# A change to a kernel

A Trainium2 kernel in raw Bass. Each change is traced through the code before it is run; then its result is given, and at the end why.

## The inputs

From the reference program:

~~~python
kernel_name = 'mk_prb_d1_jaxref_r8_77c25b'
~~~

The reference program's inputs, by name, type and shape:

~~~text
L0_attn_source: float32 [32, 256, 128]
L0_attn_Wq: float32 [16, 128, 64]
L0_attn_bq: float32 [16, 64]
L0_attn_Wk: float32 [16, 128, 64]
L0_attn_bk: float32 [16, 64]
L0_attn_Wv: float32 [16, 128, 64]
L0_attn_bv: float32 [16, 64]
L0_attn_Wc: float32 [1024, 128]
L0_attn_bc: float32 [128]
L0_ffn_gate_w: float32 [8, 128]
L0_ffn_gate_b: float32 [8]
L0_ffn_w1: float32 [8, 256, 128]
L0_ffn_b1: float32 [8, 256]
L0_ffn_w3: float32 [8, 256, 128]
L0_ffn_b3: float32 [8, 256]
L0_ffn_w2: float32 [8, 128, 128]
L0_ffn_b2: float32 [8, 128]
L0_ffn_sw1: float32 [256, 128]
L0_ffn_sb1: float32 [256]
L0_ffn_sw3: float32 [256, 128]
L0_ffn_sb3: float32 [256]
L0_ffn_sw2: float32 [128, 128]
L0_ffn_sb2: float32 [128]
~~~

## The kernel

This version passes the check below. Parts that the changes do not touch are left out, as marked.

~~~python
from contextlib import ExitStack
import numpy as np
import concourse.bass as bass
from concourse import mybir
ALU = mybir.AluOpType
ACT = mybir.ActivationFunctionType
AX = mybir.AxisListType
F32 = mybir.dt.float32
F32R = mybir.dt.float32r
I32 = mybir.dt.int32
U32 = mybir.dt.uint32
P = 128
H, DK = 16, 64
PAIRS = H // 2
DS = 4
E = 8
NE = E + 1
LIMIT = 7.0
ALPHA = 1.702
EPS = 1e-5
MASKED = -1e30
GROUP = 4
XS = 3
HALVES = 2
FIRST_R, END_R = 7, 31
D_PER_SEQ = DS - 1
class Duo:
    def __init__(self, k, end):
        self.b, self.d = divmod(k, DS)
        there = 0 <= k < DS * end
        self.shared = there and self.d == 0
        self.routed = there and self.d > 0 and FIRST_R <= self.b < END_R
        self.there = self.shared or self.routed
        if self.there:
            self.n = self.b + D_PER_SEQ * min(max(self.b - FIRST_R, 0), END_R - FIRST_R) + self.d
        if self.routed:
            self.r = D_PER_SEQ * (self.b - FIRST_R) + self.d - 1
def seq_added_at(k, end):
    if k == DS * (end - 1) + 2:
        return end - 2
    return k // DS - 2 if k % DS == 0 and 0 <= k // DS - 2 < end - 2 else None
def duo_added_at(k, end):
    u = Duo(k - 3 if k >= DS * (END_R - 1) + 4 else k - 4, end)
    return u if u.routed else None
def order_of_adds(end):
    of_tile, of_seq, n = {}, {}, 0
    for k in range(DS * end + 3):
        b = seq_added_at(k, end)
        if b is not None:
# ... lines 50 to 57 left out
def build(nc, source, Wq, bq, Wk, bk, Wv, bv, Wc, bc, gate_w, gate_b, w1, b1, w3, b3, w2, b2,
          sw1, sb1, sw3, sb3, sw2, sb2, out):
    B, L, D = source.shape
    assert D == P and L == 2 * P
    KT = L // P
    TILES = B * KT
    TOKENS = TILES * P
    GROUPS = TILES // GROUP
    HT = TILES // HALVES
    RT = 2 * HT + E
    RD = RT // 2
    assert RD * HALVES == D_PER_SEQ * (END_R - FIRST_R)
    SCALE = float(DK) ** -0.5
    QCOLS = [L - P * kt for kt in range(KT)]
    QOFF = [sum(QCOLS[:kt]) for kt in range(KT)]
    SW = sum(QCOLS)
    HALF_SEQS = B // HALVES
    LAST = DS * B
    STATS_FIRST = 3
    STATS_PARTS = [slice(0, 2 * GROUP * STATS_FIRST), slice(2 * GROUP * STATS_FIRST, TILES)]
    SMALL, CONSTS = 4, 9
    ROW = P - 1
    RT_CHOSEN, RT_COUNTED, RT_FIRST, RT_STEPS = 21, 37, 43, 52
# ... lines 81 to 84 left out
    xnT_dram = nc.dram_tensor("xnT_dram", (B, P, 2 * L), F32).ap()
    xn_dram = nc.dram_tensor("xn_dram", (TOKENS + P, P), F32).ap()
    sum_dram = nc.dram_tensor("sum_dram", (TOKENS + P, P), F32).ap()
    slots_dram = [nc.dram_tensor(f"slots_dram{h}", (P * RT, 2), I32).ap() for h in range(HALVES)]
    ctx = ExitStack()
    with ctx:
        def sb(name, shape, dt=F32):
            return ctx.enter_context(nc.sbuf_tensor(name, shape, dt))
        def ps(name):
            return ctx.enter_context(nc.psum_tensor(name, [P, 512], F32))
        def sem(name):
            return ctx.enter_context(nc.semaphore(name))
# ... lines 97 to 99 left out
        before = sb("before", [P, P], F32R)
# ... lines 101 to 103 left out
        w13 = [sb(f"w13{part}", [P, NE * 4 * P], F32R) for part in range(2)]
        w2T = sb("w2T", [P, NE * P])
        wc = sb("wc", [P, PAIRS, P])
        gateT = sb("gateT", [P, 2, E], F32R)
# ... lines 108 to 165 left out
        act_a = sb("act_a", [P, 2, 2, P])
        aT = sb("aT", [P, 2, 2, P])
        yu = sb("yu", [P, 3, 2, P])
        p_qk, p_v, p_sa, p_sb, p_sk, p_o, p_acc, p_h = [ps(n) for n in
            ("p_qk", "p_v", "p_sa", "p_sb", "p_sk", "p_o", "p_acc", "p_h")]
        p_s = [p_sa, p_sb]
        zeroed = sem("zeroed")
# ... lines 173 to 233 left out
        v_scaled = sem("v_scaled")
        av_done = sem("av_done")
        heads_ready = sem("heads_ready")
        wc_done = sem("wc_done")
        y_ready = sem("y_ready")
        added = sem("added")
        xu_in = [sem(f"xu_in{i}") for i in range(2)]
# ... lines 241 to 264 left out
        def at(table, k, first=0):
            return table.index(k) + first if k in table else None
        def group_at(k):
            return at(group_turns, k, 1)
        def gates_before(k):
            return 1 + sum(t + 1 < k for t in group_turns)
        def summed_at(k):
            late = group_at(k - 2) if k % DS == 1 else None
            now = group_at(k - 1) if k % DS else None
            return [g for g in (late, now) if g is not None]
        def w13_before(k):
            return 1 + sum(t < k for t in w13_turns)
        def w2_before(k):
            return 1 + sum(t < k for t in w2_turns)
        def duo(k):
            return Duo(k, B)
        def units_to(k):
            return 2 * sum(duo(x).there for x in range(k + 1))
        def scatters_at(h, k):
            if h == 0:
                return (4 if k in group_turns else 6 if k < 26 else 8) if 15 <= k <= 26 else 0
            return (3, 1, 2, 1)[k % DS] if k >= DS * FIRST_R + 1 else 0
        def w13_raw(e):
            return raw[:, 3 if e == E else 2 + e % 2, 0:4 * P].rearrange("p (w u d) -> p w u d", w=2, u=2)
        w2_raw = raw[:, 0, :].rearrange("p (e f) -> p e f", e=E)
        sw2_raw, gate_raw = raw_first[:, 0, :], raw_first[0:E, 1, :]
        def stats_at(k):
            return STATS_FIRST + k if 0 <= k < GROUPS // 2 - STATS_FIRST else None
        score_parts = [[(0, 0, 0), (1, 0, 0)], [(0, 1, 0), (1, 1, 0)], [(0, 0, 1), (0, 1, 1)], [(1, 0, 1), (1, 1, 1)]]
        def weight_of_tile(t):
            return slots[:, t, 1:2].bitcast(F32)
        def normalise(eng, g):
            eng.wait_ge(rstd_done, 2 if g < 2 * STATS_FIRST else 4)
            eng.wait_ge(xg_in[g % 2], 16 * (g // 2 + 1))
            eng.memset(xg[:, g % 2, :, ROW:P], 1.0)
            for t in range(GROUP):
                n = g * GROUP + t
                ins = eng.tensor_scalar(xg[:, g % 2, t, 0:ROW], xg[:, g % 2, t, 0:ROW], moments[:, n, 0:1], rstd[:, n:n + 1],
                                        ALU.add, ALU.mult)
            ins.then_inc(xn_done[g > 0], 1)
        qkv_banks = [(p_qk, p_v), (p_o, p_acc), (p_qk, p_v)]
        block = ctx.enter_context(nc.Block())
        @block.sync
        def _(sp):
            def load_x(g):
                sp.dma_start(xg[:, g % 2], x_rows[g * GROUP * P:(g + 1) * GROUP * P].rearrange("(t p) d -> p t d", p=P)).then_inc(xg_in[g % 2], 16)
# ... lines 311 to 319 left out
            def load_w13(e):
                for w, (routed, shared) in enumerate(((w1, sw1), (w3, sw3))):
                    src = routed[e] if e < E else shared
                    sp.dma_start(w13_raw(e)[:, w], src.rearrange("(u p) d -> p u d", p=P)).then_inc(raw_13_in[1 if e == E else e % 2], 16)
# ... lines 324 to 338 left out
            def store_xn(g):
                sp.wait_ge(xn_done[g > 0], max(g, 1))
                sp.dma_start(xn_dram[g * GROUP * P:(g + 1) * GROUP * P].rearrange("(t p) d -> p t d", p=P), xg[:, g % 2]).then_inc(xn_stored[g % 2], 16)
            def store_xnT(g):
                sp.wait_ge(xnT_lo, g + 1)
                for part in range(2):
                    n = GROUP // KT
                    dst = xnT_dram[g * n:(g + 1) * n].rearrange("s p (a l) -> p s a l", a=2)[:, :, part]
                    sp.dma_start(dst, xnT[part][:, g % 2].bitcast(F32).rearrange("p (s l) -> p s l", l=L)).then_inc(xnT_stored[g % 2], 16)
            def load_seq(b, par):
                sp.dma_start(xT[par][:, :, :].bitcast(F32).rearrange("p a l -> p (a l)"),
                             xnT_dram[b:b + 1].rearrange("s p n -> (s p) n")).then_inc(xT_in[par], 16)
            def copy_out(lo, hi):
                def rows(t):
                    return t[lo:hi].rearrange("(a r) d -> a (r d)", a=P)
                sp.dma_start(rows(out_rows), rows(sum_dram)).then_inc(out_stored, 16)
            def load_slots(h):
                sp.wait_ge(scattered[h], 16 * 2 * HT)
                sp.dma_start(slots[:, h * RT:(h + 1) * RT, :].rearrange("p j c -> p (j c)"),
                             slots_dram[h].rearrange("(p j) c -> p (j c)", p=P)).then_inc(slots_in[h], 16)
# ... lines 359 to 365 left out
            def init_sum(k):
                lo, hi = k * TOKENS // 4, (k + 1) * TOKENS // 4
                sp.dma_start(sum_dram[lo:hi].rearrange("(a r) d -> a (r d)", a=P), x_rows[lo:hi].rearrange("(a r) d -> a (r d)", a=P)).then_inc(sum_init, 16)
            def dstep(k):
                b, d = divmod(k, DS)
                g = group_at(k)
                if g is not None:
                    if g + 1 < GROUPS:
                        sp.wait_ge(xnT_done, g)
                        sp.wait_ge(xn_stored[(g - 1) % 2], 16 * ((g - 1) // 2 + 1))
                        load_x(g + 1)
                    store_xn(g)
                g = group_at(k - 1)
                if g is not None:
                    store_xnT(g)
                if k in range(3, 7):
                    init_sum(k - 3)
                e = at(w13_turns, k)
                if e is not None and e + 2 < E:
                    sp.wait_ge(wT_done, e + 2)
                    load_w13(e + 2)
                if k == DS * FIRST_R - 8:
                    sp.dma_start(b2_all[:, :], b2.rearrange("e (a d) -> a (e d)", a=1).to_broadcast([P, E * P])).then_inc(bias_in, 16)
                if k == DS * FIRST_R - 2:
                    load_slots(0)
                if k == DS * (FIRST_R + 10):
                    load_slots(1)
                if k == DS * (HALF_SEQS + 4):
                    need = max(adds_of_tile[RD - 1, 1], adds_of_seq[HALF_SEQS - 1]) + 1
                    sp.wait_ge(added, 16 * need)
                    copy_out(0, TOKENS // HALVES)
                if d == DS - 1 and b + 2 < B:
                    sp.wait_ge(v_proj, k + 1)
                    g = (b + 2) // (GROUP // KT)
                    sp.wait_ge(xnT_stored[g % 2], 32 * (g // 2 + 1))
                    load_seq(b + 2, b % 2)
            for k in range(LAST):
                dstep(k)
            sp.wait_ge(added, 16 * adds)
            sp.dma_start(last_sum[:, :, :], sum_dram[END_R * L:TOKENS].rearrange("(t p) d -> p t d", p=P)).then_inc(last_in, 16)
            copy_out(TOKENS // HALVES, END_R * L)
            sp.wait_ge(y_ready, B)
            sp.dma_start(out_rows[END_R * L:TOKENS].rearrange("(t p) d -> p t d", p=P), yout[(B - 1) % 2][:, :, :]).then_inc(out_stored, 16)
            sp.wait_ge(out_stored, 48)
        @block.gpsimd
        def _(pool):
# ... lines 412 to 428 left out
            pool.iota(tile_no[:, :], [[1, RT]], base=0, channel_multiplier=0,
                      allow_small_or_imprecise_dtypes=True).then_inc(consts, 1)
            empty = slots[:, 0:RT, :]
            pool.iota(empty[:, :, 0], [[0, RT]], base=TOKENS, channel_multiplier=1).then_inc(consts, 1)
# ... lines 433 to 463 left out
            def gather(u, i):
                t = 2 * u.r + i
                if t % RT == 0:
                    pool.wait_ge(slots_in[t // RT], 16)
                if u.r >= 2 and i == 0:
                    pool.wait_ge(xuT_done, u.r - 1)
                pool.indirect_dma_start(out=xu[:, u.r % 2, i, :], out_offset=None, in_=xn_dram[:, :],
                                        in_offset=bass.IndirectOffsetOnAxis(ap=slots[:, t, 0:1].bitcast(U32), axis=0)).then_inc(xu_in[u.r % 2], 16)
            def before_add(n):
                if n == 0:
                    pool.wait_ge(sum_init, 16 * 6)
                else:
                    pool.wait_ge(added, 16 * n)
            def add_tile(u, i):
                pool.wait_ge(yu_ready, 2 * u.r + i + 1)
                before_add(adds_of_tile[u.r, i])
                pool.indirect_dma_start(out=sum_dram[:, :], out_offset=bass.IndirectOffsetOnAxis(ap=slots[:, 2 * u.r + i, 0:1].bitcast(U32), axis=0),
                                        in_=yu[:, u.r % 3, i, :], in_offset=None, compute_op=ALU.add).then_inc(added, 16)
            def add_seq(b):
                pool.wait_ge(y_ready, b + 1)
                before_add(adds_of_seq[b])
                pool.dma_start(sum_dram[b * L:(b + 1) * L].rearrange("(t p) d -> p t d", p=P), yout[b % 2][:, :, :],
                               accum_op=ALU.add).then_inc(added, 16)
            def dstep(k):
                g = group_at(k)
                if g is not None:
                    normalise(pool, g)
                e = at(w13_turns, k + 1)
                if e:
                    fix_w13(e)
                if seq_added_at(k, B) is not None:
                    add_seq(seq_added_at(k, B))
                for i in range(2):
                    if duo(k + 2).routed:
                        gather(duo(k + 2), i)
                    if i == 1:
                        scatter_slots(1, k, 0, min(1, scatters_at(1, k)))
                    if duo_added_at(k, B):
                        add_tile(duo_added_at(k, B), i)
                scatter_slots(1, k, 1, scatters_at(1, k))
                scatter_slots(0, k, 0, scatters_at(0, k))
            for k in range(LAST + 3):
                dstep(k)
        @block.scalar
        def _(act):
            def load_stats(g):
                if g >= XS:
                    act.wait_ge(stats_done, g - XS + 1)
                act.dma_start(xs[:, g % XS], x_rows[g * 2 * GROUP * P:(g + 1) * 2 * GROUP * P].rearrange("(t p) d -> p t d", p=P)).then_inc(xs_in[g % XS], 16)
            def split_w13(e, bank):
                act.wait_ge(wT_done, 1 if e == E else e + 2)
                for w in range(2):
                    ins = act.activation(w13[0][:, (4 * e + 2 * w) * P:(4 * e + 2 * w + 2) * P].rearrange("p (two j) -> p two j", two=2),
                                         bank[:, 2 * P * w:2 * P * (w + 1)].rearrange("p (j two) -> p two j", two=2), ACT.Copy)
                ins.then_inc(wT_hi, 1)
            def halve_w2(e, n, bank, k):
                act.wait_ge(w2T_done, k)
                act.activation(w2T[:, e * P:(e + n) * P], bank[:, 0:n * P], ACT.Copy, scale=0.5).then_inc(w2T_ready, 1)
            def take_root(part):
                act.wait_ge(moments_done, part + 1)
                cols = STATS_PARTS[part]
                act.activation(rstd[:, cols], rstd[:, cols], ACT.Sqrt).then_inc(std_done, 1)
# ... lines 526 to 536 left out
            def split_xnT(g):
                bank = p_h if g else p_sk
                act.wait_ge(xnT_done, g + 1)
                if g >= 2:
                    act.wait_ge(xnT_stored[g % 2], 32 * (g // 2))
                act.activation(xnT[0][:, g % 2, :], bank[:, :], ACT.Copy).then_inc(xnT_hi, 1)
            def qk_evac(k, x):
                if k >= LAST:
                    return
                bank = (p_qk, p_v)[x]
# ... lines 547 to 551 left out
            def exps(k, part):
                if k >= LAST:
                    return
                if part == 0 and k >= 2:
                    act.wait_ge(av_done, k - 1)
                    act.wait_ge(rdenom_done, k - 1)
# ... lines 558 to 564 left out
            def heads_evac(k):
                if not 0 <= k < LAST:
                    return
                act.wait_ge(av_done, k + 1)
                if k >= 2:
                    act.wait_ge(wc_done, k - 1)
                act.activation(headsT[:, k % 2, :], p_o[:, :], ACT.Copy).then_inc(heads_ready, 1)
            def split_xu(u):
                act.wait_ge(xuT_done, u.r + 1)
                act.wait_ge(h_done, 2 * u.n)
                act.activation(xuT[0][:, :, :].rearrange("p i d -> p (i d)"), p_o[:, L:2 * L], ACT.Copy).then_inc(xuT_hi, 1)
            def copy_h3(u, i):
                act.wait_ge(h_done, 2 * u.n + i + 1)
                act.activation(h3[:, i, :], p_h[:, 2 * P:4 * P], ACT.Copy).then_inc(h3_ready, 1)
            def tanh(u):
                act.wait_ge(g_ready, u.n + 1)
                act.activation(th[:, :, :], gmin[:, :, :], ACT.Tanh, scale=ALPHA / 2).then_inc(tanh_done, 1)
            def evac_aT(u, other):
                act.wait_ge(aT_done, u.n + 1)
                if other.routed:
                    act.wait_ge(xuT_done, other.r + 1)
                if u.n >= 2:
                    act.wait_ge(out_done, u.n - 1)
                act.activation(aT[:, u.n % 2].rearrange("p i d -> p (i d)"), p_o[:, 0:L], ACT.Copy).then_inc(aT_ready, 1)
            def weigh(u):
                act.wait_ge(out_done, u.n + 1)
                for i in range(2):
                    if u.r >= 3:
                        act.wait_ge(added, 16 * (adds_of_tile[u.r - 3, i] + 1))
                    act.activation(yu[:, u.r % 3, i, :], p_qk[:, i * P:(i + 1) * P], ACT.Copy, scale=weight_of_tile(2 * u.r + i)).then_inc(y_weighed, 1)
            def dstep(k):
                u = duo(k)
                if duo(k - 3).routed:
                    weigh(duo(k - 3))
                if group_at(k - 1) is not None:
                    split_xnT(group_at(k - 1))
                if u.there:
                    copy_h3(u, 0)
                heads_evac(k - 2)
                qk_evac(k + 1, 0)
                qk_evac(k + 1, 1)
                exps(k, 0)
                if stats_at(k - 1) == GROUPS // 2 - 1:
                    take_root(1)
                exps(k, 1)
                if u.there:
                    copy_h3(u, 1)
                if duo(k - 1).there:
                    evac_aT(duo(k - 1), duo(k + 1))
                if duo(k + 1).routed:
                    split_xu(duo(k + 1))
                if at(w13_turns, k) is not None:
                    split_w13(at(w13_turns, k), p_o)
                if at(w2_turns, k) is not None:
                    halve_w2(4 * at(w2_turns, k), 4, p_o, at(w2_turns, k) + 2)
                exps(k, 2)
                exps(k, 3)
                if u.there:
                    tanh(u)
                g = stats_at(k - 1)
                if g is not None and g + XS < GROUPS // 2:
                    load_stats(g + XS)
                h = at(max_at, k)
                if h is not None:
                    act.wait_ge(gate_sub, h + 1)
                    act.activation(score[:, :, :], score[:, :, :], ACT.Exp).then_inc(gate_exp, 1)
# ... lines 631 to 636 left out
            qk_evac(0, 1)
            for k in range(LAST + 2):
                dstep(k)
        @block.tensor
        def _(pe):
            def three(dst, stat, mov, start, stop, **kw):
                pe.matmul(dst, stat[0], mov[0], start=start, stop=False, **kw)
                pe.matmul(dst, stat[1], mov[0], start=False, stop=False, **kw)
                return pe.matmul(dst, stat[0], mov[1], start=False, stop=stop, **kw)
            def turn_w13(e, bank):
                pe.wait_ge(raw_13_fixed, 1 if e == E else e + 2)
                for w in range(2):
                    for u in range(2):
                        ins = pe.transpose(bank[:, (2 * w + u) * P:(2 * w + u + 1) * P], w13_raw(e)[:, w, u, :], ident[:, :])
                ins.then_inc(wT_done, 1)
            def turn_w2(k):
                pe.wait_ge(raw_w2_in, 16)
                for e in range(4):
                    ins = pe.transpose(p_o[:, e * P:(e + 1) * P], w2_raw[:, 4 * k + e, :], ident[:, :])
                ins.then_inc(w2T_done, 1)
# ... lines 657 to 661 left out
            for i in range(3):
# ... lines 663 to 665 left out
                for k, bank in enumerate(qkv_banks[i]):
                    ins = pe.matmul(bank[:, :], pivot[:, :], raw[:, i, 512 * k:512 * (k + 1)], start=True, stop=True)
                ins.then_inc(qkv_turned, 1)
            turn_w13(E, p_sa)
# ... lines 670 to 672 left out
            pe.transpose(p_h[:, P:P + E], gate_raw, ident[0:E, 0:E]).then_inc(w2T_done, 1)
            def turn_xn(g, k):
                bank = p_h if g else p_sk
                pe.wait_ge(xn_done[g > 0], max(g, 1))
                if g:
                    pe.wait_ge(logits_ready, g)
                    pe.wait_ge(hgl_done, units_to(k))
                for h in range(HALVES):
                    if k > count_at[h]:
                        pe.wait_ge(rt, RT_STEPS * h + RT_COUNTED)
                for t in range(GROUP):
                    ins = pe.transpose(bank[:, t * P:(t + 1) * P], xg[:, g % 2, t, :], ident[:, :])
                ins.then_inc(xnT_done, 1)
            def gate(g, k):
                pe.wait_ge(xnT_lo, g + 1)
                pe.wait_ge(hgl_done, units_to(k))
                for t in range(GROUP):
                    cols = slice(t * P, (t + 1) * P)
                    dst = p_h[:, 2 * t * E:2 * (t + 1) * E]
                    pe.matmul(dst, xnT[0][:, g % 2, cols], gateT[:, :, :].rearrange("p a e -> p (a e)"),
                              start=True, stop=False, skip_group_check=True)
                    ins = pe.matmul(dst[:, 0:E], xnT[1][:, g % 2, cols], gateT[:, 0, :], start=False, stop=True, skip_group_check=True)
                ins.then_inc(gate_done, 1)
            def count_tokens(h, k):
                pe.wait_ge(hgl_done, units_to(k))
                pe.wait_ge(logits_ready, gates_before(k))
                pe.wait_ge(rt, RT_STEPS * h + RT_CHOSEN)
                m = chosen[:, :, :].rearrange("p t e -> p (t e)")
                pe.matmul(p_h[:, 0:HT * E], before[:, :], m, start=True, stop=True, skip_group_check=True)
                pe.matmul(p_h[:, HT * E:2 * HT * E], ones[:, :], m, start=True, stop=True, skip_group_check=True).then_inc(counted, 1)
            def project_qk(k, x):
                if k >= LAST:
                    return
                b, d = divmod(k, DS)
                par = b % 2
                bank = (p_qk, p_v)[x]
                if (d, x) == (0, 0):
                    if b < 2:
                        pe.wait_ge(first_xT, 4)
                    else:
                        pe.wait_ge(xT_in[par], 16 * (b // 2))
                if x == 0:
                    if k >= 1:
                        pe.wait_ge(qk_ready, 2 * k - 1)
                    u = duo(k - 4)
                    if u.routed:
                        pe.wait_ge(y_weighed, 2 * u.r + 2)
                elif k >= 2:
                    pe.wait_ge(v_scaled, k - 1)
                for j in range(2):
                    cols = slice((2 * d + x) * P, (2 * d + x + 1) * P)
                    ins = three(bank[:, j * L:(j + 1) * L], [w[:, j, cols] for w in wqkv],
                                [xT[par][:, part, :] for part in range(2)], start=True, stop=True)
                ins.then_inc(qk_proj, 1)
            def scores(k):
                if k >= LAST:
                    return
                def first_keys(x, hh):
                    rows = slice(DK * hh, DK * (hh + 1))
                    return pe.matmul(p_s[hh][:, x * L:(x + 1) * L], qk[rows, x, 1, 0:P], qk[rows, x, 0, :],
                                     start=True, stop=True, skip_group_check=True)
                def second_keys(x, hh):
                    rows = slice(DK * hh, DK * (hh + 1))
                    return pe.matmul(p_sk[:, (2 * hh + x) * P:(2 * hh + x + 1) * P], qk[rows, x, 1, P:L], qk[rows, x, 0, P:L],
                                     start=True, stop=True, skip_group_check=True)
                pe.wait_ge(qk_ready, 2 * k + 2)
                if k >= 1:
                    pe.wait_ge(masked, 4 * k)
                first_keys(0, 0)
                second_keys(0, 1)
                second_keys(1, 1).then_inc(scores_second, 1)
                first_keys(1, 0).then_inc(scores_first[0], 1)
                first_keys(0, 1)
                pe.wait_ge(scores_second, 2 * k + 1)
                second_keys(0, 0)
                first_keys(1, 1).then_inc(scores_first[1], 1)
                second_keys(1, 0).then_inc(scores_second, 1)
            def project_v(k):
                if k >= LAST:
                    return
                b, d = divmod(k, DS)
                if k + 1 < LAST:
                    pe.wait_ge(qk_ready, 2 * (k + 1) + 2)
                else:
                    pe.wait_ge(v_scaled, k)
                cols = slice(d * 2 * P, (d + 1) * 2 * P)
                for kt in range(KT):
                    dst = p_v[:, kt * 2 * P:(kt + 1) * 2 * P]
                    ins = three(dst, [xT[b % 2][:, part, kt * P:(kt + 1) * P] for part in range(2)],
                                [w[:, 2, cols] for w in wqkv], start=True, stop=True)
                ins.then_inc(v_proj, 1)
            def values(k):
                if not 0 <= k < LAST:
                    return
                pe.wait_ge(v_scaled, k + 1)
                if duo(k).there:
                    pe.wait_ge(aT_ready, duo(k).n + 1)
                if duo(k + 2).routed:
                    pe.wait_ge(xuT_lo, duo(k + 2).r + 1)
                if k + 1 in w13_turns:
                    pe.wait_ge(wT_lo, w13_before(k + 2))
                if k + 1 in w2_turns:
                    pe.wait_ge(w2T_ready, w2_before(k + 2))
                for x in range(2):
                    for kt in range(KT):
                        for hh in range(2):
                            rows = slice(DK * hh, DK * (hh + 1))
                            ins = pe.matmul(p_o[rows, x * L + kt * P:(x + 1) * L], vs[:, k % 2, kt, x * P + DK * hh:x * P + DK * (hh + 1)],
                                            probs[:, k % 2, x, hh, QOFF[kt]:QOFF[kt] + QCOLS[kt]],
                                            start=(kt == 0), stop=(kt == KT - 1), skip_group_check=True)
                ins.then_inc(av_done, 1)
            def out_projection(k):
                if not 0 <= k < LAST:
                    return
                b, d = divmod(k, DS)
                pe.wait_ge(heads_ready, k + 1)
                if d == 0 and b:
                    pe.wait_ge(y_ready, b)
                for x in range(2):
                    for tt in range(KT):
                        ins = pe.matmul(p_acc[:, tt * P:(tt + 1) * P], headsT[:, k % 2, x * L + tt * P:x * L + (tt + 1) * P], wc[:, 2 * d + x, :],
                                        start=(d == 0 and x == 0 and tt == 0), stop=False, skip_group_check=True)
                ins.then_inc(wc_done, 1)
            expert = {}
            def load_experts(u):
                if u.r % RD == 0:
                    pe.wait_ge(rt, RT_STEPS * (u.r // RD + 1))
                for i in range(2):
                    expert[u.r % 3, i] = pe.value_load(tile_expert[0:1, 2 * u.r + i:2 * u.r + i + 1], min_val=0, max_val=E - 1)
            def unit_in(u, i, k):
                if u.n or i:
                    pe.wait_ge(hgl_done, 2 * u.n + i)
                if i == 0 and k <= DS * FIRST_R:
                    pe.wait_ge(logits_ready, gates_before(k))
                    if group_at(k - 1) is not None:
                        pe.wait_ge(xnT_lo, group_at(k - 1) + 1)
                    for h in range(HALVES):
                        if k > count_at[h]:
                            pe.wait_ge(rt, RT_STEPS * h + RT_COUNTED)
                if u.shared:
                    stat = [xT[u.b % 2][:, part, i * P:(i + 1) * P] for part in range(2)]
                    w = [w[:, E * 4 * P:] for w in w13]
                else:
                    pe.wait_ge(xuT_lo, u.r + 1)
                    stat = [xuT[part][:, i, :] for part in range(2)]
                    where = bass.ds(expert[u.r % 3, i] * (4 * P), 4 * P)
                    w = [w[:, where] for w in w13]
                three(p_h[:, :], stat, w, start=True, stop=True).then_inc(h_done, 1)
            def unit_turn(u):
                pe.wait_ge(a_ready, u.n + 1)
                for i in range(2):
                    ins = pe.transpose(p_o[:, i * P:(i + 1) * P], act_a[:, u.n % 2, i, :], ident[:, :])
                ins.then_inc(aT_done, 1)
            def turn_xu(u):
                pe.wait_ge(xu_in[u.r % 2], 32 * (u.r // 2 + 1))
                for i in range(2):
                    ins = pe.transpose(p_o[:, L + i * P:L + (i + 1) * P], xu[:, u.r % 2, i, :], ident[:, :])
                ins.then_inc(xuT_done, 1)
            def unit_out(u, k):
                pe.wait_ge(aT_ready, u.n + 1)
                if u.shared:
                    for i in range(2):
                        ins = pe.matmul(p_acc[:, i * P:(i + 1) * P], aT[:, u.n % 2, i, :], w2T[:, E * P:], start=False, stop=False,
                                        skip_group_check=True)
                    ins.then_inc(out_done, 1)
                    return
                if k + 1 < LAST:
                    pe.wait_ge(qk_ready, 2 * (k + 1) + 1)
                where = [bass.ds(expert[u.r % 3, i] * P, P) for i in range(2)]
                for i in range(2):
                    ins = pe.matmul(p_qk[:, i * P:(i + 1) * P], aT[:, u.n % 2, i, :], w2T[:, where[i]], start=True, stop=True, skip_group_check=True)
                ins.then_inc(out_done, 1)
            def dstep(k):
                u = duo(k)
                if u.routed:
                    load_experts(u)
                scores(k)
                values(k - 2)
                for h in range(HALVES):
                    if k == count_at[h]:
                        count_tokens(h, k)
                if u.there:
                    unit_in(u, 0, k)
                project_qk(k + 1, 0)
                project_qk(k + 1, 1)
                if u.there:
                    unit_in(u, 1, k)
                if group_at(k - 1) is not None and k % DS:
                    gate(group_at(k - 1), k)
                if k in w13_turns:
                    pe.wait_ge(heads_ready, k - 1)
                    turn_w13(at(w13_turns, k), p_o)
                if k in w2_turns:
                    pe.wait_ge(heads_ready, k - 1)
                    turn_w2(at(w2_turns, k))
                out_projection(k - 2)
                if duo(k - 1).there or duo(k + 1).routed:
                    pe.wait_ge(heads_ready, k - 1)
                if duo(k - 1).there:
                    unit_turn(duo(k - 1))
                if duo(k + 1).routed:
                    turn_xu(duo(k + 1))
                project_v(k)
                if duo(k - 2).there:
                    unit_out(duo(k - 2), k)
                if group_at(k - 1) is not None and k % DS == 0:
                    gate(group_at(k - 1), k)
                if group_at(k) is not None:
                    turn_xn(group_at(k), k)
            turn_xn(0, 0)
            pe.wait_ge(weights_ready, 2)
            pe.wait_ge(qkv_bias_in, 32)
            project_qk(0, 0)
            project_qk(0, 1)
            pe.wait_ge(weights_ready, 3)
            gate(0, -1)
            pe.wait_ge(small_in, 16 * SMALL)
            for k in range(LAST + 2):
                dstep(k)
        @block.vector
        def _(dve):
            dve.memset(zeros[:, :], 0.0).then_inc(zeroed_dve, 1)
            dve.memset(ones[:, :].bitcast(F32), 1.0)
            for e in range(E):
                dve.memset(first_key[:, e:e + 1], float(E - e))
            dve.memset(restart[:, :, 1:], 1.0)
            dve.memset(restart[:, :, 0:1], 0.0).then_inc(weights_ready, 1)
            dve.wait_ge(qkv_bias_raw_in, 16 * 3)
            dve.tensor_copy(qkv_bias[1][:, :], qkv_bias[0][:, :]).then_inc(qkv_bias_hi, 1)
            dve.wait_ge(qkv_bias_hi, 1)
            dve.tensor_tensor(qkv_bias[2][:, :], qkv_bias[0][:, :], qkv_bias[1][:, :].bitcast(F32), ALU.subtract).then_inc(qkv_bias_lo, 1)
            dve.wait_ge(bias13_turned, 1)
            dve.tensor_copy(b13T[:, :, :, :], p_sb[:, 0:4 * NE].rearrange("p (u w e) -> p w u e", u=2, w=2)).then_inc(b13T_ready, 1)
            dve.wait_ge(consts, 5)
            dve.tensor_copy(before[:, :], before_f[:, :])
            def statistics(g):
                dve.wait_ge(xs_in[g % XS], 16 * (g // XS + 1))
                for t in range(2 * GROUP):
                    ins = dve.bn_stats(stats[:, g % XS, t, :], xs[:, g % XS, t, :])
                ins.then_inc(stats_done, 1)
                dve.wait_ge(stats_done, g + 1)
                for t in range(2 * GROUP):
                    ins = dve.bn_aggr(moments[:, 2 * GROUP * g + t, :], stats[:, g % XS, t, :])
                return ins
            def add_eps(part):
                dve.wait_ge(rstd_done, 2 * part + 1)
                cols = STATS_PARTS[part]
                dve.tensor_scalar(moments[:, cols, 0], moments[:, cols, 0], -1.0, None, ALU.mult)
                dve.tensor_scalar(rstd[:, cols], moments[:, cols, 1], EPS, None, ALU.add).then_inc(moments_done, 1)
            def invert_std(part):
                dve.wait_ge(std_done, part + 1)
                cols = STATS_PARTS[part]
                dve.reciprocal(rstd[:, cols], rstd[:, cols]).then_inc(rstd_done, 1)
                dve.wait_ge(rstd_done, 2 * part + 2)
            def split_w13(e, bank):
                dve.wait_ge(wT_hi, 1 if e == E else e + 2)
                for w in range(2):
                    def halves(t):
                        return t[:, (4 * e + 2 * w) * P:(4 * e + 2 * w + 2) * P].rearrange("p (two j) -> p two j", two=2)
                    ins = dve.tensor_tensor(halves(w13[1]), bank[:, 2 * P * w:2 * P * (w + 1)].rearrange("p (j two) -> p two j", two=2),
                                            halves(w13[0]).bitcast(F32), ALU.subtract)
                ins.then_inc(wT_lo, 1)
            for g in range(STATS_FIRST):
                ins = statistics(g)
            ins.then_inc(rstd_done, 1)
            add_eps(0)
            invert_std(0)
            normalise(dve, 0)
            for i in range(3):
                dve.wait_ge(qkv_hi, i + 1)
                for k, bank in enumerate(qkv_banks[i]):
                    cols = slice(512 * k, 512 * (k + 1))
                    ins = dve.tensor_tensor(wqkv[1][0:ROW, i, cols], bank[0:ROW, :], wqkv[0][0:ROW, i, cols].bitcast(F32), ALU.subtract)
                ins.then_inc(weights_ready if i == 2 else qkv_lo, 1)
            def split_xnT(g):
                dve.wait_ge(xnT_hi, g + 1)
                if g >= 2:
                    dve.wait_ge(xnT_stored[g % 2], 32 * (g // 2))
                dve.tensor_tensor(xnT[1][:, g % 2, :], (p_h if g else p_sk)[:, :], xnT[0][:, g % 2, :].bitcast(F32), ALU.subtract).then_inc(xnT_lo, 1)
            steps_done = [0]
            def then(ins):
                steps_done[0] += 1
                ins.then_inc(rt, 1)
                dve.wait_ge(rt, steps_done[0])
            def over_experts(t):
                return t[:, :].unsqueeze(2).to_broadcast([P, HT, E])
            def subtract_max(h):
                lg = logits[:, h * HT:(h + 1) * HT, :]
                dve.wait_ge(logits_ready, GROUPS // HALVES * (h + 1))
                then(dve.tensor_reduce(red[0][:, :], lg, AX.X, ALU.max))
                dve.tensor_tensor(score[:, :, :], lg, over_experts(red[0]), ALU.subtract).then_inc(gate_sub, 1)
            def gate_softmax(h):
                dve.wait_ge(consts, CONSTS)
                dve.wait_ge(gate_exp, h + 1)
                then(dve.tensor_reduce(red[0][:, :], score[:, :, :], AX.X, ALU.add))
                then(dve.reciprocal(red[1][:, :], red[0][:, :]))
                then(dve.tensor_tensor(score[:, :, :], score[:, :, :], over_experts(red[1]), ALU.mult))
                then(dve.tensor_tensor(ranked[:, :, :], score[:, :, :], gate_bb[:, :].unsqueeze(1).to_broadcast([P, HT, E]), ALU.add))
            def choose(h, c):
                keys = first_key[:, :].unsqueeze(1).to_broadcast([P, HT, E])
                then(dve.tensor_reduce(red[0][:, :], ranked[:, :, :], AX.X, ALU.max))
                then(dve.tensor_tensor(scratch[:, :, :], ranked[:, :, :], over_experts(red[0]), ALU.is_equal))
                then(dve.tensor_tensor(scratch[:, :, :], scratch[:, :, :], keys, ALU.mult))
                then(dve.tensor_reduce(red[0][:, :], scratch[:, :, :], AX.X, ALU.max))
                then(dve.tensor_tensor(hit[c][:, :, :], keys, over_experts(red[0]), ALU.is_equal))
                if c == 0:
                    then(dve.scalar_tensor_tensor(out=ranked[:, :, :], in0=hit[0][:, :, :], scalar=MASKED, in1=ranked[:, :, :],
                                                  op0=ALU.mult, op1=ALU.add))
            def weigh_choice(h, c):
                then(dve.tensor_tensor(scratch[:, :, :], hit[c][:, :, :], score[:, :, :], ALU.mult))
                then(dve.tensor_reduce(weight[c][:, :], scratch[:, :, :], AX.X, ALU.add))
                then(dve.tensor_copy(pairs[:, h, c, :, 1].bitcast(F32), weight[c][:, :]))
                then(dve.tensor_copy(pairs[:, h, c, :, 0], token_no[:, h * HT:(h + 1) * HT]))
            def sum_choices(h):
                then(dve.tensor_tensor(chosen[:, :, :], hit[0][:, :, :], hit[1][:, :, :], ALU.add))
                assert steps_done[0] == RT_STEPS * h + RT_CHOSEN, steps_done[0]
# ... lines 989 to 1000 left out
            def place_tokens(h):
                then(dve.tensor_tensor(upto[:, :, :], upto[:, :, :], count[:, :, :], ALU.subtract))
                then(dve.tensor_tensor(upto[:, :, :], upto[:, :, :], per_e[3][:, :].unsqueeze(2).to_broadcast([P, E, HT]), ALU.add))
                then(dve.tensor_tensor(ranked[:, :, :], p_h[:, 0:HT * E].rearrange("p (t e) -> p t e", e=E),
                                       upto[:, :, :].rearrange("p e t -> p t e"), ALU.add))
                assert steps_done[0] == RT_STEPS * h + RT_COUNTED, steps_done[0]
            def place_choice(h, c):
                then(dve.tensor_tensor(scratch[:, :, :], hit[c][:, :, :], ranked[:, :, :], ALU.mult))
                then(dve.tensor_reduce(slot_f[0][:, :], scratch[:, :, :], AX.X, ALU.add))
                then(dve.tensor_copy(slot_i[0][:, :], slot_f[0][:, :]))
                then(dve.tensor_single_scalar(slot_i[1][:, :], slot_i[0][:, :], P - 1, ALU.bitwise_and))
                then(dve.tensor_single_scalar(slot_i[2][:, :], slot_i[0][:, :], 7, ALU.arith_shift_right))
                then(dve.scalar_tensor_tensor(out=slot_row[:, h, c, :], in0=slot_i[1][:, :], scalar=float(RT), in1=slot_i[2][:, :],
                                              op0=ALU.mult, op1=ALU.add))
            def number_tiles(h):
                then(dve.tensor_tensor(end_cmp[:, :, :], tile_no[:, :].unsqueeze(2).to_broadcast([P, RT, E]),
                                       per_e[2][:, :].unsqueeze(1).to_broadcast([P, RT, E]), ALU.is_ge))
                then(dve.tensor_reduce(tile_e[:, :], end_cmp[:, :, :], AX.X, ALU.add))
                then(dve.tensor_scalar(tile_expert[:, h * RT:(h + 1) * RT], tile_e[:, :], float(E - 1), None, ALU.min))
                assert steps_done[0] == RT_STEPS * (h + 1), steps_done[0]
            def sum_logits(g):
                dve.wait_ge(gate_done, g + 1)
                lg = logits[:, g * GROUP:(g + 1) * GROUP, :]
                halves = p_h[:, 0:2 * GROUP * E].rearrange("p (t a e) -> p t e a", a=2, e=E)
                dve.tensor_reduce(lg, halves, AX.X, ALU.add).then_inc(logits_ready, 1)
            def mask_and_max(k, part):
                if k >= LAST:
                    return
                if k >= 1:
                    dve.wait_ge(probs_ready, 4 * (k - 1) + part + 1)
                if part < 2:
                    dve.wait_ge(scores_first[part], k + 1)
                else:
                    dve.wait_ge(scores_second, 2 * k + 2)
                for x, hh, kt in score_parts[part]:
                    cols = slice(QOFF[kt], QOFF[kt] + QCOLS[kt])
                    scores = p_sk[:, (2 * hh + x) * P:(2 * hh + x + 1) * P] if kt else p_s[hh][:, x * L:(x + 1) * L]
                    ins = dve.tensor_tensor_reduce(out=masked_s[:, x, hh, cols], in0=scores,
                                                   in1=mask[:, 0:QCOLS[kt]], scale=-SCALE, scalar=-MASKED,
                                                   op0=ALU.add, op1=ALU.min, accum_out=neg_max[:, x, hh, kt:kt + 1])
                ins.then_inc(masked, 1)
            def invert_denom(k):
                if k >= LAST:
                    return
                dve.wait_ge(probs_ready, 4 * k + 4)
                dve.reciprocal(rdenom[:, k % 2], denom[:, k % 2]).then_inc(rdenom_done, 1)
            def scale_values(k):
                if k >= LAST:
                    return
                dve.wait_ge(rdenom_done, k + 1)
                dve.wait_ge(v_proj, k + 1)
                if k >= 2:
                    dve.wait_ge(av_done, k - 1)
                dve.tensor_tensor(vs[:, k % 2].rearrange("p t (h k) -> p t h k", h=4),
                                  p_v[:, :].rearrange("p (t h k) -> p t h k", t=KT, h=4),
                                  rdenom[:, k % 2].unsqueeze(3).to_broadcast([P, KT, 4, DK]), ALU.mult).then_inc(v_scaled, 1)
            def split_xu(u):
                dve.wait_ge(xuT_hi, u.r + 1)
                dve.tensor_tensor(xuT[1][:, :, :].rearrange("p i d -> p (i d)"), p_o[:, L:2 * L],
                                  xuT[0][:, :, :].rearrange("p i d -> p (i d)").bitcast(F32), ALU.subtract).then_inc(xuT_lo, 1)
            def unit_product(u, i):
                dve.wait_ge(h3_ready, 2 * u.n + i + 1)
                dve.tensor_tensor(hgl[:, i, :], p_h[:, 0:2 * P], h3[:, i, :], ALU.mult).then_inc(hgl_done, 1)
            def unit_clip(u):
                dve.wait_ge(hgl_done, 2 * u.n + 2)
                dve.tensor_scalar(gmin[:, :, :], hgl[:, :, 0:P], LIMIT, None, ALU.min).then_inc(g_ready, 1)
            def unit_clip_linear(u):
                dve.tensor_scalar(lclip[:, :, :], hgl[:, :, P:2 * P], LIMIT, -LIMIT, ALU.min, ALU.max).then_inc(l_ready, 1)
            def unit_gate(u):
                dve.wait_ge(tanh_done, u.n + 1)
                dve.scalar_tensor_tensor(out=tg[:, :, :], in0=th[:, :, :], scalar=1.0, in1=gmin[:, :, :],
                                         op0=ALU.add, op1=ALU.mult).then_inc(tg_done, 1)
            def unit_linear(u):
                dve.wait_ge(tg_done, u.n + 1)
                if u.n >= 2:
                    dve.wait_ge(aT_done, u.n - 1)
                dve.scalar_tensor_tensor(out=act_a[:, u.n % 2], in0=lclip[:, :, :], scalar=1.0, in1=tg[:, :, :],
                                         op0=ALU.add, op1=ALU.mult).then_inc(a_ready, 1)
            def add_bias(u):
                if u.r == 0:
                    dve.wait_ge(bias_in, 16)
                for i in range(2):
                    t = 2 * u.r + i
                    e = dve.value_load(tile_expert[0:1, t:t + 1], min_val=0, max_val=E - 1)
                    dve.wait_ge(y_weighed, t + 1)
                    dve.scalar_tensor_tensor(out=yu[:, u.r % 3, i, :], in0=b2_all[:, bass.ds(e * P, P)], scalar=weight_of_tile(t),
                                             in1=yu[:, u.r % 3, i, :], op0=ALU.mult, op1=ALU.add).then_inc(yu_ready, 1)
            def finish(b):
                dve.wait_ge(wc_done, DS * (b + 1))
                if b >= 2:
                    dve.wait_ge(added, 16 * (adds_of_seq[b - 2] + 1))
                base = out_bias[:, 2, :].unsqueeze(1).to_broadcast([P, KT, P])
                if b == B - 1:
                    dve.wait_ge(last_based, 1)
                    base = last_sum[:, :, :]
                dve.tensor_tensor(yout[b % 2][:, :, :], p_acc[:, 0:L].rearrange("p (t d) -> p t d", t=KT), base, ALU.add).then_inc(y_ready, 1)
            def base_of_last():
                dve.wait_ge(last_in, 16)
                dve.tensor_tensor(last_sum[:, :, :], last_sum[:, :, :], out_bias[:, 2, :].unsqueeze(1).to_broadcast([P, KT, P]),
                                  ALU.add).then_inc(last_based, 1)
            def dstep(k):
                u = duo(k)
                mask_and_max(k, 0)
                if u.there:
                    unit_product(u, 0)
                mask_and_max(k, 1)
                if group_at(k - 1) is not None:
                    split_xnT(group_at(k - 1))
                mask_and_max(k, 2)
                mask_and_max(k, 3)
                if u.there:
                    unit_product(u, 1)
                if duo(k + 1).routed:
                    split_xu(duo(k + 1))
                if u.there:
                    unit_clip(u)
                    unit_clip_linear(u)
                for g in summed_at(k):
                    sum_logits(g)
                if at(w13_turns, k) is not None:
                    split_w13(at(w13_turns, k), p_o)
                g = stats_at(k)
                if g is not None:
                    ins = statistics(g)
                    if g == GROUPS // 2 - 1:
                        ins.then_inc(rstd_done, 1)
                        add_eps(1)
                if stats_at(k - 1) == GROUPS // 2 - 1:
                    invert_std(1)
                for h in range(HALVES):
                    if k == max_at[h]:
                        subtract_max(h)
                    if k == softmax_at[h]:
                        gate_softmax(h)
                    if k == first_at[h]:
                        choose(h, 0)
                    if k == second_at[h]:
                        choose(h, 1)
                        sum_choices(h)
                    if k == place_at[h]:
                        place_tiles(h)
                    if k == place_second_at[h]:
                        place_choice(h, 1)
                if duo(k - 3).routed:
                    add_bias(duo(k - 3))
                invert_denom(k)
                scale_values(k)
                for h in range(HALVES):
                    if k == first_at[h]:
                        weigh_choice(h, 0)
                    if k == second_at[h]:
                        weigh_choice(h, 1)
                    if k == place_at[h]:
                        place_tokens(h)
                    if k == place_first_at[h]:
                        place_choice(h, 0)
                        assert steps_done[0] == RT_STEPS * h + RT_FIRST, steps_done[0]
                    if k == place_second_at[h]:
                        number_tiles(h)
                if k == LAST + 1:
                    base_of_last()
                if k > DS and k % DS == 1:
                    finish(k // DS - 1)
                if u.there:
                    unit_gate(u)
                    unit_linear(u)
            split_xnT(0)
            dve.wait_ge(xnT_lo, 1)
            for par in range(2):
                dve.tensor_copy(xT[par][:, 1, :], xnT[1][:, 0, par * L:(par + 1) * L].bitcast(F32)).then_inc(first_xT, 1)
            split_w13(E, p_sa)
            dve.wait_ge(gate_hi, 1)
            dve.tensor_tensor(gateT[:, 1, :], p_h[:, P:P + E], gateT[:, 0, :].bitcast(F32), ALU.subtract).then_inc(weights_ready, 1)
            dve.wait_ge(small_in, 16 * SMALL)
            dve.tensor_tensor(out_bias[:, 2, :], out_bias[:, 0, :], out_bias[:, 1, :], ALU.add)
            sum_logits(0)
            for k in range(LAST + 2):
                dstep(k)
_INS = ["source", "Wq", "bq", "Wk", "bk", "Wv", "bv", "Wc", "bc"], ["gate_w", "gate_b", "w1", "b1", "w3", "b3", "w2", "b2",
        "sw1", "sb1", "sw3", "sb3", "sw2", "sb2"]
def kernel(**inputs):
    import numpy as np
    import concourse.bacc as bacc
    from concourse.bass_utils import run_bass_kernel_spmd
    nc = bacc.Bacc("TRN2", target_bir_lowering=False, num_devices=1)
    names = [f"L0_attn_{n}" for n in _INS[0]] + [f"L0_ffn_{n}" for n in _INS[1]]
    arrays = {f"in_{n}": np.ascontiguousarray(inputs[n]) for n in names}
    args = [nc.dram_tensor(n, a.shape, F32, kind="ExternalInput").ap() for n, a in arrays.items()]
    out = nc.dram_tensor("out_0", arrays["in_L0_attn_source"].shape, F32, kind="ExternalOutput").ap()
    build(nc, *args, out)
    return run_bass_kernel_spmd(nc, [arrays], core_ids=[0]).results[0]["out_0"]
~~~

## The check

Each version is built for the chip and then run in the instruction-level simulator with its race detector on. The run must end, and the outputs must be finite and agree with the reference within bounds. A version can fail by a data race, a semaphore race, a deadlock, NaN or inf, wrong values, a read of memory that it has not written, or a refusal by the build. The simulator fills memory that was never written with NaN and refuses most reads of bytes that still belong to an earlier tile.

## Change 1, to the kernel above

~~~diff
--- before.py
+++ after.py
@@ -765,6 +765,8 @@
                 if not 0 <= k < LAST:
                     return
                 pe.wait_ge(v_scaled, k + 1)
+                if k:
+                    pe.wait_ge(heads_ready, k)
                 if duo(k).there:
                     pe.wait_ge(aT_ready, duo(k).n + 1)
                 if duo(k + 2).routed:
@@ -786,12 +788,10 @@
                     return
                 b, d = divmod(k, DS)
                 pe.wait_ge(heads_ready, k + 1)
-                if d == 0 and b:
-                    pe.wait_ge(y_ready, b)
                 for x in range(2):
                     for tt in range(KT):
                         ins = pe.matmul(p_acc[:, tt * P:(tt + 1) * P], headsT[:, k % 2, x * L + tt * P:x * L + (tt + 1) * P], wc[:, 2 * d + x, :],
-                                        start=(d == 0 and x == 0 and tt == 0), stop=False, skip_group_check=True)
+                                        start=False, stop=False, skip_group_check=True)
                 ins.then_inc(wc_done, 1)
             expert = {}
             def load_experts(u):
@@ -831,8 +831,10 @@
             def unit_out(u, k):
                 pe.wait_ge(aT_ready, u.n + 1)
                 if u.shared:
+                    if u.b:
+                        pe.wait_ge(y_ready, u.b)
                     for i in range(2):
-                        ins = pe.matmul(p_acc[:, i * P:(i + 1) * P], aT[:, u.n % 2, i, :], w2T[:, E * P:], start=False, stop=False,
+                        ins = pe.matmul(p_acc[:, i * P:(i + 1) * P], aT[:, u.n % 2, i, :], w2T[:, E * P:], start=(i == 0), stop=False,
                                         skip_group_check=True)
                     ins.then_inc(out_done, 1)
                     return
@@ -848,6 +850,7 @@
                     load_experts(u)
                 scores(k)
                 values(k - 2)
+                out_projection(k - 3)
                 for h in range(HALVES):
                     if k == count_at[h]:
                         count_tokens(h, k)
@@ -865,7 +868,6 @@
                 if k in w2_turns:
                     pe.wait_ge(heads_ready, k - 1)
                     turn_w2(at(w2_turns, k))
-                out_projection(k - 2)
                 if duo(k - 1).there or duo(k + 1).routed:
                     pe.wait_ge(heads_ready, k - 1)
                 if duo(k - 1).there:
@@ -887,7 +889,7 @@
             pe.wait_ge(weights_ready, 3)
             gate(0, -1)
             pe.wait_ge(small_in, 16 * SMALL)
-            for k in range(LAST + 2):
+            for k in range(LAST + 3):
                 dstep(k)
         @block.vector
         def _(dve):
@@ -1115,6 +1117,8 @@
                 if u.there:
                     unit_clip(u)
                     unit_clip_linear(u)
+                if k > DS and k % DS == 2:
+                    finish(k // DS - 1)
                 for g in summed_at(k):
                     sum_logits(g)
                 if at(w13_turns, k) is not None:
@@ -1159,8 +1163,6 @@
                         number_tiles(h)
                 if k == LAST + 1:
                     base_of_last()
-                if k > DS and k % DS == 1:
-                    finish(k // DS - 1)
                 if u.there:
                     unit_gate(u)
                     unit_linear(u)
@@ -1174,7 +1176,7 @@
             dve.wait_ge(small_in, 16 * SMALL)
             dve.tensor_tensor(out_bias[:, 2, :], out_bias[:, 0, :], out_bias[:, 1, :], ALU.add)
             sum_logits(0)
-            for k in range(LAST + 2):
+            for k in range(LAST + 3):
                 dstep(k)
 _INS = ["source", "Wq", "bq", "Wk", "bk", "Wv", "bv", "Wc", "bc"], ["gate_w", "gate_b", "w1", "b1", "w3", "b3", "w2", "b2",
         "sw1", "sb1", "sw3", "sb3", "sw2", "sb2"]
~~~

### Trace

1. The hunks, in order.
 - `values(k)`: new wait `heads_ready >= k` for k > 0; guards PSUM bank p_o.
 - `out_projection`: loses `if d == 0 and b: pe.wait_ge(y_ready, b)`; its matmuls into p_acc all get `start=False`.
 - `unit_out`, shared branch: gains `y_ready >= u.b` for u.b > 0, and `start=(i == 0)` on p_acc.
 - PE `dstep`: `out_projection(k - 3)` after `values(k - 2)`; the later `out_projection(k - 2)` goes.
 - PE loop: LAST + 3 trips.
 - DVE `dstep`: `finish(k // DS - 1)` moves from k % 4 == 1, late in the step, to k % 4 == 2, after `unit_clip_linear`.
 - DVE loop: LAST + 3 trips. No new buffer, shape or operand kind.

2. Does each p_acc group still open once and first? `Duo(4b)` is shared for every b, so `unit_out(duo(k - 2), k)` runs the shared branch at k = 4b+2. `out_projection(4b)` now runs at k = 4b+3, and `out_projection(4b+3)` at k = 4b+6.
 - First trip: k=2 is `unit_out` for b=0, with `start` on columns 0:128. k=3, 4, 5, 6 are the projections 0 to 3. Later at k=6 comes `unit_out` for b=1.
 - In step 6 `out_projection(3)` stands before `unit_out`, so the old group ends before the new start.
 The Trainium skill's PSUM page says a first matmul clears the bits of the whole 2 KiB bank over the written quadrants. The i=0 output has 128 partitions, so all bits go. The i=1 matmul without start finds clear bits in columns 128:256 and overwrites. The later projections add to both. The sum holds the same terms as before: two x for each of four d, plus the shared expert.

3. Can the new start overwrite a sum that DVE still reads? `finish(b-1)` reads p_acc and increments `y_ready`. The shared `unit_out` of b waits `y_ready >= b` before its first matmul. The only p_acc writes between the last projection of b-1 and that wait would be other projections; `out_projection(4b)` comes one step later on the same queue. The removed wait therefore has its successor at the group's new first writer.

4. Does `finish` see all terms? It waits `wc_done >= DS * (b + 1)`, which the last projection of b gives. Matmuls complete in program order, as the skill's TensorE page states, so that increment also covers the shared unit issued at 4b+2.

5. Do PE and DVE block each other in step k = 4b+2? PE waits for `y_ready` near the end of the step; DVE gives it in the middle of the same step.
 - DVE's `finish(b-1)` needs `wc_done` 4b, from PE `out_projection(k - 3)` early in step k. That needs `heads_ready >= k-2`, from ACT `heads_evac(k-3)` in ACT step k-1.
 - DVE work before `finish` in step k: the masks need `scores(k)`; `unit_product(u, 1)` needs `unit_in(u, 1, k)`; `split_xu(duo(k+1))` needs `turn_xu` and ACT's copy. On PE all of these stand before `unit_out`.
 - ACT before that copy runs `evac_aT(duo(k-1), ...)`: it needs `unit_turn` and `turn_xu` of step k, also before `unit_out`, and `out_done >= u.n - 1`, met by earlier steps' outputs.
 - PE up to `unit_out` needs nothing that DVE does after `finish` in step k: `unit_turn` needs `a_ready` of duo k-1 from step k-1, and `project_v` needs `qk_ready` from ACT.
 Part of `exps` and `qk_evac` is left out; their printed waits on `av_done` and `rdenom_done` are at k-1. No cycle appears.

6. Does `finish` meet the Pool's adds? `finish(b)` at 4b+6 waits for the add of sequence b-2, which Pool issues at step 4b after tiles whose DVE bias steps are already past. For the special case, `add_seq(30)` is at Pool step 126 if B=32, and `finish(30)` is at DVE step 126. It waits on `add_seq(28)` at Pool step 120, and not on `add_tile(duo(123))`, which follows. The order in `order_of_adds` is partly left out; the waits use its numbers unchanged.

7. p_o after the projection's move: previously `out_projection(k-2)` waited `heads_ready >= k-1` before the next step's `values(k-1)` overwrote p_o. Now `values(k-1)` itself waits `heads_ready >= k-1`. At k=3, `values(1)` waits 1, which `heads_evac(0)` gives. The other p_o writers in PE `dstep`, `turn_w13`, `turn_w2`, `unit_turn` and `turn_xu`, keep explicit `pe.wait_ge(heads_ready, k - 1)` waits. The new wait asks for ACT step k-1's evacuation, itself fed by `values(k-3)`, so it cannot wait on itself.

8. headsT is two deep, and projections now lag one more step. `heads_evac(k)` waits `wc_done >= k-1`, so `out_projection(k-2)`, the last reader of that slot, has completed. ACT's `heads_evac(k-2)` in step k needs `out_projection(k-4)`, done in PE step k-1. This closes both the overwrite and a deadlock.

9. Did the old projection's wait make operands ready for the first shared `unit_out` at k=2? It reads aT and w2T's last block. `aT_ready >= 1` comes from ACT `evac_aT(duo(0))` in ACT step 1, after ACT's own setup in its queue. The setup halving is among the left-out lines, so its position is not printed; the visible loop's `halve_w2` calls follow only `w2_turns`.

10. Tail, LAST = 4B. PE's last step LAST+2 runs `out_projection(LAST-1)`; its `heads_ready >= LAST` comes from ACT step LAST+1, the final ACT trip. DVE step LAST+2 has k % 4 == 2 and runs `finish(B-1)`. `base_of_last` ran at LAST+1 and gives `last_based`. SP's `last_in` depends on all Pool adds, the last sequence add being B-2, not B-1, so no circle forms. At LAST+2 the other helpers fall through their `k >= LAST` or `there` guards; duo(LAST-1) has b = B-1, outside the routed range when B=32, which the RD assert fits. SP's `y_ready >= B` is then met.

11. Semaphores: `y_ready` and `wc_done` each keep one incrementing engine, in order, and all waits are thresholds on monotonic counts. `skip_group_check=True` remains on every changed matmul.

12. Weighing: no printed line leaves an access unordered, a wait unmet or a term lost. The riskiest new access is the starting shared matmul on p_acc against `finish` of the previous sequence, closed by `pe.wait_ge(y_ready, u.b)`. The early p_o overwrite is closed by the new wait in `values`. The version is expected to pass.

Verdict before the run: it passes the check (chance of passing: 90 in 100).

### Result

The version passed the check. It also gave the right result on a Trainium2 chip.

## Why change 1 passed

A near version failed with a data race:

~~~text
PsumBankConflict: PSUM bank conflict (core 0): PE WRITE(p_o) and the earlier Activation READ(p_o) both use PSUM bank 5, partitions 0-31, and nothing orders them: the earlier instruction is Activation instruction #2088 and engine PE is only synchronized with Activation instructions through #2087.
Prior Instruction I-7080 : ACT Activation wait:S[wc_done]>=124 out=[dt.float32@headsT_set+512:[[1024, 128], [1, 512]]] in=[dt.float32@p_o_set:[[512, 128], [1, 512]], 0, 1, 0] func=ActivationFunctionType.Copy  update:S[heads_ready]++1
[cut]
~~~

From that version to this one:

~~~diff
--- before.py
+++ after.py
@@ -766,4 +766,6 @@
                     return
                 pe.wait_ge(v_scaled, k + 1)
+                if k:
+                    pe.wait_ge(heads_ready, k)
                 if duo(k).there:
                     pe.wait_ge(aT_ready, duo(k).n + 1)
~~~

Moving `out_projection` from k-2 to k-3 removes the wait `heads_ready >= k-1` that used to stand before the next step's `values(k-1)` rewrote p_o. The added `pe.wait_ge(heads_ready, k)` in `values(k)` restores that order.

The near version lacks only this wait. Its blamed read waits `wc_done>=124`; by `act.wait_ge(wc_done, k - 1)` that is `heads_evac(125)`. The PE write is not named; it is likely `values(126)` in step 128 (the RD assert gives B = 32, LAST = 128). By then PE has waited only for heads_ready 125, in step 127's `out_projection(124)`, and `out_projection(125)` comes after `values(126)`. In step 127 the guarded wait is skipped: duo(126) and duo(128) are not there.

Earlier steps are likely covered by `scores(k)`: its `qk_ready` wait needs `qk_evac`, which ACT issues after `heads_evac(k-3)`. At k = LAST `scores` returns at once. The increments in `qk_evac` are left out.

The deciding rule is the skill's PSUM page: two engines on one bank and quadrant must be ordered by a semaphore. The message agrees. p_acc holds because the shared `unit_out` takes over both the start and the `y_ready` wait. The near version on a chip: not run.

The trace in hindsight. The forecast was right. Step 7 decided it: it named the lost `heads_ready` order on p_o and the new line that restores it. Steps 2 to 4 close the move of the p_acc start. Step 7 does not mention that `scores` likely hides the gap until the tail; the near version's message shows where it opens. Steps 5, 6 and 9 touched left-out lines (`exps` and `qk_evac`, `order_of_adds`, the setup halving). The pass settles their deadlock, ordering and readiness doubts for this version, and the chip run gave the right result too.

To carry over. When a PE consumer is moved a step later, list each overwrite that its semaphore wait also guarded, and check the drain steps separately, where helpers that return early no longer supply a covering wait.
